# A change to a kernel

A Trainium2 kernel in raw Bass. Each change is traced through the code before it is run; then its result is given, and at the end why.

## The reference

~~~python
import numpy as np
import jax
import jax.numpy as jnp
def _softmax(x, axis=-1):
    return jax.nn.softmax(x, axis=axis)
def _gelu(x):
    return jax.nn.gelu(x, approximate=True)
def _silu(x):
    return jax.nn.silu(x)
def _sigmoid(x):
    return jax.nn.sigmoid(x)
def _layernorm(x, axis=-1, eps=1e-05):
    m = jnp.mean(x, axis=axis, keepdims=True)
    v = jnp.var(x, axis=axis, keepdims=True)
    return (x - m) / jnp.sqrt(v + eps)
def _scatter_add(tgt, idx, src, axis=0):
    return tgt.at[idx].add(src)
def _segment_sum(src, seg, n):
    return jax.ops.segment_sum(src, seg, n)
kernel_name = 'mk_adj_preln_d1_adj_r2_48ab88'
def setup_inputs(seed: int=0):
    np.random.seed(seed)
    _w = jnp.asarray
    def _rec_inputs():
        import jax
        import jax.numpy as jnp
        _gk = jax.random.key(seed)
        x = -0.0005207 + 1.001 * jax.random.normal(jax.random.fold_in(_gk, 1), (8192, 128), jnp.float32)
        _w = (1.0 + jnp.arange(8192, dtype=jnp.float32)) ** (-0.5)
        _w = _w / _w.mean()
        _pij = jnp.clip(0.00195312 * _w[:, None] * _w[None, :], 0.0, 1.0)
        _a = jax.random.uniform(jax.random.fold_in(_gk, 2), (8192, 8192)) < _pij
        adj = _a.astype(jnp.int32)
        return (x, adj)
    x, adj = _rec_inputs()
    def _L0_gnn_setup():
        import jax, jax.numpy as jnp
        import numpy as np
        ALPHA = 0.2
        NEG_INF = -9000000000000000.0
        key = jax.random.key(seed)
        k1, k2, k3, k4 = jax.random.split(key, 4)
        N, F_in, F_out = (4096, 128, 128)
        x = jax.random.normal(k1, (N, F_in), dtype=jnp.float32)
        adj = jax.random.randint(k2, (N, N), 0, 2, dtype=jnp.int32)
        W = jax.random.normal(k3, (F_in, F_out), dtype=jnp.float32) * (1.0 / np.sqrt(F_in))
        a = jax.random.normal(k4, (2 * F_out, 1), dtype=jnp.float32) * 0.05
        return {'x': x, 'adj': adj, 'W': W, 'a': a}
    _L0_gnn_all = _L0_gnn_setup()
    _L0_gnn_in = {k: v for k, v in _L0_gnn_all.items() if k in ('W', 'a')}
    del _L0_gnn_all
    return {'x': x, 'adj': adj, 'L0_gnn_W': _L0_gnn_in['W'], 'L0_gnn_a': _L0_gnn_in['a']}
def reference(x, adj, L0_gnn_W, L0_gnn_a):
    import jax
    import jax.numpy as jnp
    def _L0_gnn_ref(x, adj, W, a):
        import jax, jax.numpy as jnp
        import numpy as np
        ALPHA = 0.2
        NEG_INF = -9000000000000000.0
        h = x @ W
        F_out = h.shape[1]
        a1 = a[:F_out, 0]
        a2 = a[F_out:, 0]
        s1 = h @ a1
        s2 = h @ a2
        e = jax.nn.leaky_relu(s1[:, None] + s2[None, :], negative_slope=ALPHA)
        scores = jnp.where(adj > 0, e, NEG_INF)
        attention = jax.nn.softmax(scores, axis=1)
        h_prime = attention @ h
        return jax.nn.elu(h_prime)
    h = jnp.maximum(_layernorm(x, axis=-1), 0.0)
    x = x + _L0_gnn_ref(h, adj, L0_gnn_W, L0_gnn_a)
    return x
_drawn_inputs = setup_inputs
def setup_inputs(seed=0):
    import zlib
    import numpy as np
    out = dict(_drawn_inputs(seed))
    spreads = {}
    factors = {}
    for name, (base, spread) in spreads.items():
        noise = np.random.default_rng([zlib.crc32(name.encode()), seed]).standard_normal(out[name].shape)
        drawn = base * np.exp(spread * noise) if base else spread * noise
        out[name] = jnp.asarray(drawn.astype(out[name].dtype))
    for name, factor in factors.items():
        out[name] = (out[name] * factor).astype(out[name].dtype)
    return out
~~~

## The kernel

This version passes the check below.

~~~python
import concourse.bass as bass
from concourse import mybir
from contextlib import ExitStack
dt = mybir.dt
ALU = mybir.AluOpType
ACT = mybir.ActivationFunctionType
AX = mybir.AxisListType
RMAX = bass.bass_isa.ReduceOp.max
ALPHA = 0.2
EPS = 1e-5
TWO, SIGN = 0x40, 0x80
EDGE = TWO | SIGN
TWO4, SIGN4 = TWO * 0x01010101, SIGN * 0x01010101
FP16_TOP = 32768.0
def build(nc, x, adj, W, a, out):
    N, F = x.shape
    P = 128
    NB = N // P
    NQ = 4
    QC = N // NQ
    NH = 2
    CC = QC // NH
    NS = 4
    NT = CC // 128
    NK = 4
    NJ = NH * NT * NK
    NI = NB // 2
    CH = 2 * NH
    R = F + 1
    UW = 2 * R + 6
    CW = CC // 4
    G = NJ // NK
    XP = 4
    GP = G // XP
    f32, f16, u32 = dt.float32, dt.float16, dt.uint32
    x_tiles = x.rearrange("(n l m r) f -> n m l r f", l=4, m=32, r=2)
    x_quarters = x.rearrange("(g i p m) f -> g p i m f", g=NQ, p=P, m=GP)
    out_tiles = out.rearrange("(n l m r) f -> n m l r f", l=4, m=32, r=2)
    adj_view = adj.rearrange("(n l s e r) (g c) -> g r s n e l c", l=4, s=NS, e=8, r=2, g=NQ)
    ctx = ExitStack()
    with ctx:
        def sb(name, shape, d):
            return ctx.enter_context(nc.sbuf_tensor(name, shape, d))
        def bank(name):
            return ctx.enter_context(nc.psum_tensor(name, [P, 512], f32))
        def sem(name):
            return ctx.enter_context(nc.semaphore(name))
        raw = sb("raw", [P, CH * NS * CC], dt.int32)
        edge = sb("edge", [P, NH, NS * CC], dt.uint8)
        code = sb("code", [P, NH, NS * CC], dt.int8)
        minus = sb("minus", [P, NH, NS * CW], u32)
        plus = sb("plus", [P, NH, NS * CW], u32)
        uv = sb("uv", [P, NJ, 2 * UW], f16)
        s2row = sb("s2row", [P, QC], f32)
        s1bias = sb("s1bias", [P, NB, NS], f32)
        s1_now = sb("s1_now", [P, 2, NS], f32)
        a_plus = sb("a_plus", [P, NB], f32)
        a_now = sb("a_now", [P, 2], f32)
        a_minus = sb("a_minus", [P, NB], f32)
        h_bound = sb("h_bound", [P, 1], f32)
        mean_h = sb("mean_h", [P, F], f32)
        scaled_plus = sb("scaled_plus", [P, 2, 2 * R], f32)
        both = sb("both", [P, 2, 2 * R], f32)
        empty = sb("empty", [P, 2], f32)
        den = sb("den", [P, 2], f32)
        rden = sb("rden", [P, 2], f32)
        rscale = sb("rscale", [P, 2], f32)
        ident = sb("ident", [P, P], f32)
        w_sb = sb("w_sb", [P, F], f32)
        a_sb = sb("a_sb", [P, 2], f32)
        wa_rep = sb("wa_rep", [P, 2, 32], f32)
        colsum = sb("colsum", [P, G], f32)
        colmean = sb("colmean", [P, 1], f32)
        s1col = sb("s1col", [P, NB], f32)
        small = sb("small", [P, 13], f32)
        hn_t_high = sb("hn_t_high", [P, G // 2, NK * P], f32)
        bexp = sb("bexp", [P, 2, NJ], f32)
        bscaled = sb("bscaled", [P, 2, NJ], f32)
        uv_more = sb("uv_more", [P, 2, NK, F], f32)
        zmax = sb("zmax", [P, 3, NB], f32)
        hn = sb("hn", [P, 4, NQ, F], f32)
        slot_words = NS * CC
        raw_slot = [raw[:, q * slot_words:(q + 1) * slot_words].rearrange("p (s c) -> p s c", s=NS)
                    for q in range(CH)]
        raw_rows = [raw[:, q * slot_words:(q + 1) * slot_words].rearrange("p (s c) -> p s c", s=2)
                    for q in range(CH)]
        uv_flat = uv[:, :, :].rearrange("p j c -> p (j c)")
        x_sb = uv_flat[:, 0:2 * NB * F].bitcast(f32).rearrange("p (i g m f) -> p i g m f", i=XP, g=NQ, f=F)
        low_start = 3 * NJ // 4 * 2 * UW
        hn_t_low = uv_flat[:, low_start:low_start + N].bitcast(f32).rearrange("p (m n) -> p m n", n=NK * P)
        hn_t = [hn_t_low[:, m, :] for m in range(G // 2)] + [hn_t_high[:, m, :] for m in range(G // 2)]
        hn_t_parts = [t[:, GP * i:GP * (i + 1), :] for t in (hn_t_low, hn_t_high[:, :, :]) for i in range(2)]
        ring2 = [t[:, :, :].rearrange("p i c -> p (i c)")[:, 0:NK * F].rearrange("p (k f) -> p k f", f=F)
                 for t in (scaled_plus, both)]
        uv32 = [[hn[:, 0, :, :], hn[:, 1, :, :]], [hn[:, 2, :, :], hn[:, 3, :, :]], ring2,
                [uv_more[:, w, :, :] for w in range(2)]]
        UVR = len(uv32)
        fallback, y, ymin, yexp, positive, xres, result = [
            hn[:, i // 2, 2 * (i % 2):2 * (i % 2) + 2, :] for i in range(7)]
        early = uv_flat[:, low_start - N:low_start].bitcast(f32)
        sel = early[:, 0:NQ * P].rearrange("p (g q a) -> p g q a", g=NQ, q=NQ)
        ln = early[:, NQ * P:NQ * P + 8 * NB].rearrange("p (i b) -> p i b", b=NB)
        stats = early[:, NQ * P + 8 * NB:NQ * P + 14 * NB].rearrange("p (b i) -> p b i", i=6)
        s1_turned = early[:, NQ * P + 14 * NB:NQ * P + 22 * NB].rearrange("p (t a) -> p t a", a=32)
        later = NQ * P + 22 * NB
        w_t, w_sq, colmean_rep, ones = [early[:, later + P * i:later + P * (i + 1)] for i in range(4)]
        sums = uv_more[:, :, :, :].rearrange("p w k f -> p (w k f)")[:, 0:2 * R]\
            .rearrange("p (i c) -> p i c", c=R)
        s2_turned = uv_flat[:, 0:2 * NJ * 32].bitcast(f32).rearrange("p (j a) -> p j a", a=32)
        edge_words = [edge[:, h, :].bitcast(u32) for h in range(NH)]
        code_words = [code[:, h, :].bitcast(u32) for h in range(NH)]
        acc_plus = [bank(f"acc_plus{i}") for i in range(2)]
        acc_minus = [bank(f"acc_minus{i}") for i in range(2)]
        work = [bank(f"work{i}") for i in range(4)]
        s2_ps = [acc_plus[0], acc_minus[0]]
        s1_ps = acc_plus[1]
        misc_ps = acc_minus[1]
        mean_ps = acc_minus[1][:, 0:F]
        s1b_ps = acc_minus[1][:, 512 - NS * NB:512]
        x_started = [sem(f"x_started{g}") for g in range(NQ)]
        x_landed = {i: sem(f"x_landed{i}") for i in range(1, XP)}
        w_landed = sem("w_landed")
        adj_landed = [sem(f"adj_landed{q}") for q in range(CH)]
        adj_landed_pool = [sem(f"adj_landed_pool{q}") for q in range(CH)]
        ident_ready = sem("ident_ready")
        ones_ready = sem("ones_ready")
        weights_step = sem("weights_step")
        pe_weights = sem("pe_weights")
        bound_root = sem("bound_root")
        stats_step = sem("stats_step")
        var_ready = sem("var_ready")
        root_ready = sem("root_ready")
        hn_act = sem("hn_act")
        scaled = sem("scaled")
        hn_pool = sem("hn_pool")
        turned = sem("turned")
        evac_dve = sem("evac_dve")
        evac_act = sem("evac_act")
        s1_mm = sem("s1_mm")
        s1_transposed = sem("s1_transposed")
        s1_spread_mm = sem("s1_spread_mm")
        s1bias_ready = sem("s1bias_ready")
        s2_mm = sem("s2_mm")
        s2_copied = sem("s2_copied")
        s1col_ready = sem("s1col_ready")
        minus_one = sem("minus_one")
        s2_step = sem("s2_step")
        s2max_ready = sem("s2max_ready")
        bexp_ready = sem("bexp_ready")
        aexp_ready = sem("aexp_ready")
        mean_step = sem("mean_step")
        mean_mm = sem("mean_mm")
        rstd_ready = sem("rstd_ready")
        s2_maxima = sem("s2_maxima")
        s2_turned_parts = sem("s2_turned_parts")
        bscaled_ready = sem("bscaled_ready")
        den_ready = sem("den_ready")
        h_mm = sem("h_mm")
        uv32_ready = sem("uv32_ready")
        high_ready = sem("high_ready")
        low_pool = sem("low_pool")
        low_dve = sem("low_dve")
        edge_dve = sem("edge_dve")
        signs_ready = sem("signs_ready")
        s1_fetched = sem("s1_fetched")
        code_ready = sem("code_ready")
        code_turned = sem("code_turned")
        masks_ready = sem("masks_ready")
        chunk_summed = sem("chunk_summed")
        pair_factors = sem("pair_factors")
        plus_scaled = sem("plus_scaled")
        both_added = sem("both_added")
        sums_ready = sem("sums_ready")
        finish_step = sem("finish_step")
        elu_exp = sem("elu_exp")
        xres_landed = sem("xres_landed")
        result_ready = sem("result_ready")
        result_stored = sem("result_stored")
        FINISH_STEPS = 9
        POOL_GROUPS = (2, 3, 6, 7, 10, 11, 14, 15)
        DVE_EVACS = (11, 13, 15)
        LOW_DVE = (0, 2, 4, 14)
        block = ctx.enter_context(nc.Block())
        def parity(n, q):
            return q % 2 if isinstance(n, int) and n == 0 else q // NH
        def half(n, q):
            return q // 2 if isinstance(n, int) and n == 0 else q % NH
        def load_first(eng, q):
            for s in range(NS):
                for g in range(NQ):
                    eng.dma_start(raw_slot[q][32 * g:32 * g + 32, s, :],
                                  adj_view[g, q % 2, s, 0, :, :, CC * (q // 2):CC * (q // 2 + 1)])\
                        .then_inc(adj_landed[q], 16)
        def load_rows(eng, n, q, landed):
            for s in range(2):
                for g in (0, 2, 1, 3):
                    eng.dma_start(raw_rows[q][32 * g:32 * g + 32, s, :],
                                  adj_view[g, q // 2, 2 * (q % 2) + s, n, :, :, :]).then_inc(landed, 16)
        def load_x(eng, i, quarters, landed):
            for g in quarters:
                eng.dma_start(x_sb[:, i, g, :, :], x_quarters[g, :, i, :, :])\
                    .then_inc(landed, 16)
        def by_set(gr):
            return hn_t_parts[gr // GP].rearrange("f t (k n) -> f k t n", k=NK)[:, gr % GP, :, :]\
                .rearrange("f t (g b) -> f t g b", g=NQ)
        def by_node(bank_):
            return bank_[:, :].rearrange("f (g t b) -> f t g b", g=NQ, t=NK)
        def by_quarter(row, i):
            return row.rearrange("p (g t) -> p g t", g=NQ)[:, :, NK * XP * i:NK * XP * (i + 1)]
        def pool_groups(gr):
            return len([g for g in POOL_GROUPS if g <= gr])
        def wait_normalised(eng, gr):
            eng.wait_ge(hn_act, gr + 1 - pool_groups(gr))
            if pool_groups(gr):
                eng.wait_ge(hn_pool, pool_groups(gr))
        def evacs_dve(gr):
            return len([g for g in DVE_EVACS if g <= gr])
        def wait_evacuated(eng, gr):
            if evacs_dve(gr):
                eng.wait_ge(evac_dve, evacs_dve(gr))
            if gr + 1 > evacs_dve(gr):
                eng.wait_ge(evac_act, gr + 1 - evacs_dve(gr))
        def lows_dve(gr):
            return len([g for g in LOW_DVE if g <= gr])
        def lows_pool(gr):
            return 2 * (gr + 1) - lows_dve(gr)
        def low_part(eng, gr, w):
            lo = uv[:, NK * gr:NK * gr + NK, UW * w + R:UW * w + R + F]
            hi = uv[:, NK * gr:NK * gr + NK, UW * w:UW * w + F]
            return eng.tensor_tensor(lo, uv32[gr % UVR][w], hi, ALU.subtract)
        @block.sync
        def _(sp):
            for g in range(NQ):
                load_x(sp, 0, (g,), x_started[g])
            sp.dma_start(w_sb[:, :], W).then_inc(w_landed, 16)
            for i in range(2):
                sp.dma_start(a_sb[:, i:i + 1], a[i * F:(i + 1) * F, :]).then_inc(w_landed, 16)
            for i in range(1, XP):
                load_x(sp, i, range(NQ), x_landed[i])
            for q in range(CH):
                load_first(sp, q)
            for q in range(CH):
                sp.wait_ge(edge_dve, q + 1)
                load_rows(sp, 1, q, adj_landed[q])
            sp.wait_ge(low_pool, lows_pool(G - 1))
            sp.wait_ge(low_dve, lows_dve(G - 1))
            sp.dma_start(xres[:, :, :], x_tiles[0, :, :, :, :]).then_inc(xres_landed, 16)
            with sp.Fori(2, NI) as n:
                sp.wait_ge(result_ready, n - 1)
                sp.dma_start(out_tiles[n - 2, :, :, :, :], result[:, :, :])\
                    .then_inc(result_stored, 16)
                sp.dma_start(xres[:, :, :], x_tiles[n - 1, :, :, :, :]).then_inc(xres_landed, 16)
            sp.wait_ge(result_ready, NI - 1)
            sp.dma_start(out_tiles[NI - 2, :, :, :, :], result[:, :, :]).then_inc(result_stored, 16)
            sp.dma_start(xres[:, :, :], x_tiles[NI - 1, :, :, :, :]).then_inc(xres_landed, 16)
            sp.wait_ge(result_ready, NI)
            sp.dma_start(out_tiles[NI - 1, :, :, :, :], result[:, :, :]).then_inc(result_stored, 16)
            sp.wait_ge(result_stored, 16 * NI)
        @block.gpsimd
        def _(pool):
            pool.memset(ident[:, :], 0.0).then_inc(ident_ready, 1)
            pool.wait_ge(ident_ready, 1)
            pool.affine_select(out=ident[:, :], in_=ident[:, :], compare_op=ALU.not_equal, fill=1.0,
                               base=0, pattern=[[-1, P]], channel_multiplier=1).then_inc(ident_ready, 1)
            pool.wait_ge(ident_ready, 2)
            for g in range(NQ):
                for q in range(NQ):
                    pool.tensor_copy(sel[:, g, q, :], ident[:, 32 * g:32 * g + 32]).then_inc(ident_ready, 1)
            for i, gr in enumerate(POOL_GROUPS):
                def along(row):
                    return ln[:, row, NQ * gr:NQ * gr + NQ].rearrange("p (g o) -> p g o", o=1)\
                        .to_broadcast([P, NQ, F])
                pool.wait_ge(rstd_ready, gr // GP + 1)
                if gr >= 4:
                    pool.wait_ge(turned, gr - 3)
                pool.tensor_tensor(hn[:, gr % 4, :, :], x_sb[:, gr // GP, :, gr % GP, :], along(7), ALU.mult)\
                    .then_inc(scaled, 1)
                pool.wait_ge(scaled, i + 1)
                pool.tensor_tensor(hn[:, gr % 4, :, :], hn[:, gr % 4, :, :], along(3), ALU.add)\
                    .then_inc(hn_pool, 1)
            def refill(n, q):
                pool.wait_ge(edge_dve, CH * n + q - CH + 1)
                load_rows(pool, n, q, adj_landed_pool[q])
            pool.wait_ge(s2_step, 1)
            pool.partition_all_reduce(small[:, 1:2], small[:, 0:1], P, RMAX).then_inc(s2max_ready, 1)
            for gr in range(G):
                for w in range(1 if gr in LOW_DVE else 2):
                    pool.wait_ge(high_ready, 2 * gr + w + 1)
                    low_part(pool, gr, w).then_inc(low_pool, 1)
            with pool.Fori(2, NI) as n:
                for q in range(CH):
                    refill(n, q)
        @block.scalar
        def _(act):
            def signs(n, q, groups):
                c = CH * n + q
                h, slot = half(n, q), q % 2
                looped = not isinstance(n, int)
                if groups[0] == 0 and (looped or c >= 2):
                    act.wait_ge(code_turned, c - 1)
                    if looped and q % NH == 0:
                        act.wait_ge(s1_fetched, 2 * n - 3 + parity(n, q))
                for s in groups:
                    bias = s1_now[:, parity(n, q), s:s + 1] if looped else s1bias_at(n, q, s)
                    act.activation(code[:, slot, s * CC:(s + 1) * CC], s2row[:, h * CC:(h + 1) * CC],
                                   ACT.Sign, bias=bias).then_inc(signs_ready, 1)
            def fetch_s1(n, par):
                act.activation(s1_now[:, par:par + 1, :], s1bias[:, bass.ds(2 * n + par, 1), :], ACT.Copy)\
                    .then_inc(s1_fetched, 1)
            def chunk(n, q):
                signs(n, q, range(NS))
            def s1bias_at(n, q, s):
                b = 2 * n + parity(n, q)
                return s1bias[:, bass.ds(b, 1), s:s + 1].rearrange("p b s -> p (b s)")
            def scale_plus(pair, par):
                first = isinstance(pair, int) and pair == 0
                act.wait_ge(chunk_summed, CH * pair + (3 + par if first else NH * par + NH))
                act.wait_ge(pair_factors, pair + 1)
                act.activation(scaled_plus[:, par, :], acc_plus[par][:, 0:2 * R], ACT.Copy,
                               scale=a_now[:, par:par + 1]).then_inc(plus_scaled, 1)
            def fetch_factors(pair):
                act.activation(a_now[:, :], a_plus[:, bass.ds(2 * pair, 2)], ACT.Copy)\
                    .then_inc(pair_factors, 1)
            def elu_exponential(pair):
                act.wait_ge(finish_step, FINISH_STEPS * pair + 8)
                act.activation(yexp[:, :, :], ymin[:, :, :], ACT.Exp).then_inc(elu_exp, 1)
            def root(i):
                part = slice(i * NB // XP, (i + 1) * NB // XP)
                act.wait_ge(var_ready, i + 1)
                act.activation(ln[:, 2, part], ln[:, 1, part], ACT.Sqrt).then_inc(root_ready, 1)
            def normalise(gr):
                act.wait_ge(rstd_ready, gr // GP + 1)
                if gr >= 4:
                    act.wait_ge(turned, gr - 3)
                for g in range(NQ):
                    b = NQ * gr + g
                    ins = act.activation(hn[:, gr % 4, g, :], x_sb[:, gr // GP, g, gr % GP, :], ACT.Identity,
                                         scale=ln[:, 7, b:b + 1], bias=ln[:, 3, b:b + 1])
                ins.then_inc(hn_act, 1)
            def evacuate(gr):
                act.wait_ge(turned, gr + 1)
                act.activation(by_set(gr), by_node(work[gr % 4]), ACT.Relu,
                               accum_out=colsum[:, gr:gr + 1]).then_inc(evac_act, 1)
            def s2_rows(i):
                act.wait_ge(s2_mm, i + 1)
                act.activation(s2row[:, 512 * i:512 * (i + 1)].rearrange("p (m b k) -> p m k b", k=NK, b=32),
                               s2_ps[i % 2][:, :].rearrange("p (m k b) -> p m k b", k=NK, b=32),
                               ACT.Copy).then_inc(s2_copied, 1)
            root(0)
            for gr in range(G):
                if gr not in POOL_GROUPS:
                    normalise(gr)
                if gr % GP == 1 and gr // GP + 1 < XP:
                    root(gr // GP + 1)
                if gr == 4:
                    act.wait_ge(weights_step, 4)
                    act.activation(small[:, 3:4], small[:, 2:3], ACT.Sqrt, scale=float(F)).then_inc(bound_root, 1)
                if gr >= 2 and gr - 2 not in DVE_EVACS:
                    evacuate(gr - 2)
                if gr in (10, 14):
                    s2_rows(gr // 4 - 2)
            act.wait_ge(minus_one, 1)
            for gr in (G - 2, G - 1):
                if gr not in DVE_EVACS:
                    evacuate(gr)
            act.wait_ge(s1bias_ready, 1)
            act.wait_ge(s2_copied, 2)
            signs(0, 0, (0,))
            s2_rows(2)
            act.activation(small[:, 12:13], small[:, 7:8], ACT.Exp)
            s2_rows(3)
            signs(0, 0, (1,))
            def high_parts(gr):
                for w in range(2):
                    act.wait_ge(uv32_ready, 2 * gr + w + 1)
                    act.activation(uv[:, NK * gr:NK * gr + NK, UW * w:UW * w + F],
                                   uv32[gr % UVR][w], ACT.Copy).then_inc(high_ready, 1)
            act.wait_ge(s2_turned_parts, XP)
            act.wait_ge(s2_step, 3)
            act.activation(bexp[:, 0, :], s2_turned[:, :, 0], ACT.Exp, bias=small[:, 4:5]).then_inc(bexp_ready, 1)
            act.activation(bexp[:, 1, :], s2_turned[:, :, 0], ACT.Exp, bias=small[:, 5:6],
                           scale=ALPHA).then_inc(bexp_ready, 1)
            signs(0, 0, (2, 3))
            high_parts(0)
            signs(0, 1, (0,))
            high_parts(1)
            signs(0, 1, (1,))
            high_parts(2)
            signs(0, 1, (2, 3))
            high_parts(3)
            high_parts(4)
            signs(0, 2, (0,))
            high_parts(5)
            signs(0, 2, (1, 2))
            high_parts(6)
            signs(0, 2, (3,))
            high_parts(7)
            high_parts(8)
            signs(0, 3, (0, 1))
            high_parts(9)
            signs(0, 3, (2,))
            high_parts(10)
            signs(0, 3, (3,))
            high_parts(11)
            signs(1, 0, (0,))
            high_parts(12)
            signs(1, 0, (1,))
            high_parts(13)
            signs(1, 0, (2,))
            high_parts(14)
            high_parts(15)
            signs(1, 0, (3,))
            act.wait_ge(s2_step, 6)
            act.activation(a_plus[:, :], zmax[:, 1, :], ACT.Exp).then_inc(aexp_ready, 1)
            act.activation(a_minus[:, :], zmax[:, 2, :], ACT.Exp).then_inc(aexp_ready, 1)
            act.wait_ge(aexp_ready, 1)
            fetch_factors(0)
            signs(1, 1, (0,))
            scale_plus(0, 0)
            signs(1, 1, (1, 2, 3))
            scale_plus(0, 1)
            chunk(1, 2)
            chunk(1, 3)
            elu_exponential(0)
            def iteration(n):
                fetch_factors(n - 1)
                scale_plus(n - 1, 0)
                fetch_s1(n, 0)
                chunk(n, 0)
                chunk(n, 1)
                fetch_s1(n, 1)
                chunk(n, 2)
                scale_plus(n - 1, 1)
                chunk(n, 3)
                elu_exponential(n - 1)
            with act.Fori(2, NI) as n:
                iteration(n)
            act.wait_ge(plus_scaled, NB - 2)
            fetch_factors(NI - 1)
            scale_plus(NI - 1, 0)
            scale_plus(NI - 1, 1)
            elu_exponential(NI - 1)
        @block.vector
        def _(dve):
            dve.memset(ones[:, :], 1.0).then_inc(ones_ready, 1)
            dve.memset(small[:, 7:8], -1.0).then_inc(minus_one, 1)
            step = [0]
            def after(ins):
                step[0] += 1
                ins.then_inc(stats_step, 1)
                dve.wait_ge(stats_step, step[0])
            def variances(i):
                part = slice(i * NB // XP, (i + 1) * NB // XP)
                if i:
                    dve.wait_ge(x_landed[i], 16 * NQ)
                for g in range(NQ):
                    if i == 0:
                        dve.wait_ge(x_started[g], 16)
                    for m in range(GP * i, GP * (i + 1)):
                        ins = dve.bn_stats(stats[:, NQ * m + g, :], x_sb[:, m // GP, g, m % GP, :])
                after(ins)
                mean_e, m2_e = stats[:, part, 1], stats[:, part, 2]
                mean_o, m2_o = stats[:, part, 4], stats[:, part, 5]
                dve.tensor_tensor(ln[:, 4, part], mean_e, mean_o, ALU.subtract)
                dve.tensor_tensor(ln[:, 5, part], m2_e, m2_o, ALU.add)
                after(dve.tensor_tensor(ln[:, 0, part], mean_e, mean_o, ALU.add))
                dve.tensor_scalar(ln[:, 5, part], ln[:, 5, part], 1.0 / F, EPS, ALU.mult, ALU.add)
                after(dve.scalar_tensor_tensor(ln[:, 6, part], ln[:, 4, part], 0.25, ln[:, 4, part],
                                               ALU.mult, ALU.mult))
                dve.tensor_tensor(ln[:, 1, part], ln[:, 6, part], ln[:, 5, part], ALU.add).then_inc(var_ready, 1)
            def inverse_roots(i):
                part = slice(i * NB // XP, (i + 1) * NB // XP)
                dve.wait_ge(root_ready, i + 1)
                after(dve.reciprocal(ln[:, 3, part], ln[:, 2, part]))
                after(dve.tensor_tensor(ln[:, 4, part], ln[:, 3, part], ln[:, 3, part], ALU.mult))
                after(dve.scalar_tensor_tensor(ln[:, 5, part], ln[:, 4, part], -0.5, ln[:, 1, part],
                                               ALU.mult, ALU.mult))
                after(dve.scalar_tensor_tensor(ln[:, 7, part], ln[:, 5, part], 1.5, ln[:, 3, part],
                                               ALU.add, ALU.mult))
                dve.scalar_tensor_tensor(ln[:, 3, part], ln[:, 0, part], -0.5, ln[:, 7, part],
                                         ALU.mult, ALU.mult).then_inc(rstd_ready, 1)
            def evacuate(groups):
                for gr in groups:
                    dve.wait_ge(turned, gr + 1)
                    dve.tensor_scalar(by_set(gr), by_node(work[gr % 4]), 0.0, None, ALU.max, ALU.add,
                                      accum_out=colsum[:, gr:gr + 1]).then_inc(evac_dve, 1)
            def weights():
                dve.wait_ge(w_landed, 48)
                dve.tensor_tensor(w_sq, w_sb[:, :], w_sb[:, :], ALU.mult).then_inc(weights_step, 1)
                dve.wait_ge(pe_weights, 1)
                dve.tensor_copy(w_t, misc_ps[:, 0:F]).then_inc(weights_step, 1)
            def weights_end():
                dve.wait_ge(ones_ready, 1)
                dve.wait_ge(pe_weights, 3)
                for i in range(2):
                    ins = dve.tensor_scalar(wa_rep[:, i, :], ones[:, 0:32], misc_ps[:, 128 + i:129 + i], None,
                                            ALU.mult)
                ins.then_inc(weights_step, 1)
                dve.reduce_max(small[:, 2:3], misc_ps[:, 256:256 + F], AX.X).then_inc(weights_step, 1)
            def bound():
                dve.wait_ge(bound_root, 1)
                dve.tensor_scalar(h_bound[:, :], small[:, 3:4], 1e-30, None, ALU.max).then_inc(weights_step, 1)
                dve.wait_ge(weights_step, 5)
                dve.reciprocal(small[:, 6:7], h_bound[:, :]).then_inc(weights_step, 1)
            def s1_turn(i):
                dve.wait_ge(s1_mm, i + 1)
                if i:
                    dve.wait_ge(s1_spread_mm, i)
                for n in range(2):
                    for r in range(2):
                        rows = s1_ps[:, :].rearrange("p (n l s e r) -> p n r s e l", n=2, l=4, s=NS, r=2)
                        t = 2 * NS * n + NS * r
                        ins = dve.transpose(s1_turned[:, t:t + NS, :].rearrange("p s (e l) -> p s e l", l=4),
                                            rows[:, n, r, :, :, :])
                ins.then_inc(s1_transposed, 1)
            def s1_copy(i):
                dve.wait_ge(s1_spread_mm, i + 1)
                dve.tensor_copy(by_quarter(s1bias[:, :, :].rearrange("p b s -> p (b s)"), i),
                                by_quarter(s1b_ps, i)).then_inc(s1bias_ready, 1)
            def s2_largest(i):
                dve.wait_ge(s2_copied, i + 1)
                dve.reduce_max(small[:, 8 + i:9 + i], s2row[:, 512 * i:512 * (i + 1)], AX.X).then_inc(s2_maxima, 1)
            def s2_turn(i):
                if i == 0:
                    wait_normalised(dve, GP - 1)
                dve.transpose(s2_turned[:, 16 * i:16 * (i + 1), :].rearrange("p (t k) a -> p t k a", k=NK),
                              s2row[:, 512 * i:512 * (i + 1)].rearrange("p (t b k) -> p t k b", b=32, k=NK))\
                    .then_inc(s2_turned_parts, 1)
            def denominators(h):
                sets = slice(NJ // NH * h, NJ // NH * (h + 1))
                for w in range(2):
                    dve.tensor_scalar(uv[:, sets, UW * w + F], bexp[:, w, sets], FP16_TOP, None,
                                      ALU.mult).then_inc(den_ready, 1)
                dve.wait_ge(den_ready, 4 * h + 2)
                for w in range(2):
                    dve.scalar_tensor_tensor(uv[:, sets, UW * w + R + F], bexp[:, w, sets], FP16_TOP,
                                             uv[:, sets, UW * w + F], ALU.mult, ALU.subtract)\
                        .then_inc(den_ready, 1)
            def constants():
                dve.wait_ge(s1bias_ready, XP)
                for s in range(NS):
                    rows = slice(32 * s, 32 * s + 32)
                    ins = dve.tensor_copy(s1col[rows, :], s1bias[rows, :, s])
                ins.then_inc(s1col_ready, 1)
                dve.wait_ge(s1col_ready, 1)
                dve.tensor_scalar(zmax[:, 0, :], s1col[:, :], small[:, 1:2], None, ALU.add).then_inc(s2_step, 1)
                dve.wait_ge(s2_step, 4)
                dve.tensor_scalar(zmax[:, 1, :], zmax[:, 0, :], 1.0 - ALPHA, 0.0, ALU.mult, ALU.min)\
                    .then_inc(s2_step, 1)
                dve.tensor_scalar(zmax[:, 2, :], zmax[:, 0, :], ALPHA - 1.0, 0.0, ALU.mult, ALU.min)\
                    .then_inc(s2_step, 1)
            def first_edges(q):
                dve.wait_ge(adj_landed[q], 256)
                if q >= 2:
                    dve.wait_ge(code_ready, q - 1)
                dve.tensor_scalar(edge[:, q % 2, :], raw_slot[q].rearrange("p s c -> p (s c)"),
                                  0.0, float(EDGE), ALU.is_gt, ALU.mult).then_inc(edge_dve, 1)
            def edges(n, par):
                for s2 in range(2):
                    q = 2 * par + s2
                    if isinstance(n, int) and n == 1:
                        dve.wait_ge(adj_landed[q], 384)
                    else:
                        dve.wait_ge(adj_landed_pool[q], 128 * n - 128)
                    if s2 == 0:
                        dve.wait_ge(code_ready, CH * n + 2 * par)
                    dve.tensor_scalar(edge[:, :, 2 * s2 * CC:(2 * s2 + 2) * CC].rearrange("p h (s c) -> p s h c", c=CC),
                                      raw_rows[q].rearrange("p s (h c) -> p s h c", c=CC),
                                      0.0, float(EDGE), ALU.is_gt, ALU.mult).then_inc(edge_dve, 1)
            def codes(n, q):
                c = CH * n + q
                slot = q % 2
                dve.wait_ge(edge_dve, c + 1 if isinstance(n, int) and n == 0 else CH * n + q // 2 * 2 + 2)
                dve.wait_ge(signs_ready, NS * c + NS)
                dve.scalar_tensor_tensor(code_words[slot], code_words[slot], TWO4, edge_words[slot],
                                         ALU.bitwise_xor, ALU.bitwise_and).then_inc(code_ready, 1)
            def masks(n, q, first=False):
                c = CH * n + q
                slot = q % 2
                dve.wait_ge(code_ready, c + 1)
                if not first:
                    dve.wait_ge(chunk_summed, c - 1)
                dve.transpose(plus[:, slot, :].rearrange("p (t s a) -> p s t a", s=NS, a=32),
                              code_words[slot].rearrange("p (s t b) -> p s t b", s=NS, b=32))\
                    .then_inc(code_turned, 1)
                dve.wait_ge(code_turned, c + 1)
                dve.tensor_scalar(minus[:, slot, :], plus[:, slot, :], SIGN4, 1,
                                  ALU.bitwise_and, ALU.logical_shift_right).then_inc(masks_ready, 1)
            def chunk(n, q):
                codes(n, q)
                masks(n, q)
            def add_minus(b, par):
                dve.wait_ge(plus_scaled, b + 1)
                dve.scalar_tensor_tensor(both[:, par, :], acc_minus[par][:, 0:2 * R], a_minus[:, bass.ds(b, 1)],
                                         scaled_plus[:, par, :], ALU.mult, ALU.add).then_inc(both_added, 1)
                dve.wait_ge(both_added, b + 1)
                dve.tensor_tensor(sums[:, par, :], both[:, par, 0:R], both[:, par, R:2 * R],
                                  ALU.add).then_inc(sums_ready, 1)
            def finish(pair, first=False):
                base = FINISH_STEPS * pair
                if not first:
                    dve.wait_ge(result_ready, pair)
                dve.wait_ge(sums_ready, 2 * pair + 2)
                dve.tensor_scalar(empty[:, :], sums[:, :, F], 0.0, None, ALU.is_equal).then_inc(finish_step, 1)
                dve.scalar_tensor_tensor(den[:, :], sums[:, :, F], 0.0, sums[:, :, F],
                                         ALU.is_equal, ALU.add).then_inc(finish_step, 1)
                dve.wait_ge(finish_step, base + 2)
                dve.reciprocal(rden[:, :], den[:, :]).then_inc(finish_step, 1)
                for par in range(2):
                    dve.tensor_scalar(fallback[:, par, :], mean_h[:, :], empty[:, par:par + 1], None,
                                      ALU.mult).then_inc(finish_step, 1)
                dve.wait_ge(finish_step, base + 3)
                dve.tensor_scalar(rscale[:, :], rden[:, :], h_bound[:, :], None, ALU.mult).then_inc(finish_step, 1)
                dve.wait_ge(finish_step, base + 6)
                for par in range(2):
                    ins = dve.scalar_tensor_tensor(y[:, par, :], sums[:, par, 0:F], rscale[:, par:par + 1],
                                                   fallback[:, par, :], ALU.mult, ALU.add)
                ins.then_inc(finish_step, 1)
                dve.wait_ge(finish_step, base + 7)
                dve.tensor_scalar(ymin[:, :, :], y[:, :, :], 0.0, None, ALU.min).then_inc(finish_step, 1)
            def put_result(pair, first=False):
                base = FINISH_STEPS * pair
                dve.wait_ge(xres_landed, 16 * pair + 16)
                dve.scalar_tensor_tensor(positive[:, :, :], y[:, :, :], 0.0, xres[:, :, :],
                                         ALU.max, ALU.add).then_inc(finish_step, 1)
                dve.wait_ge(finish_step, base + 9)
                dve.wait_ge(elu_exp, pair + 1)
                if not first:
                    dve.wait_ge(result_stored, 16 * pair)
                dve.scalar_tensor_tensor(result[:, :, :], yexp[:, :, :], -1.0, positive[:, :, :],
                                         ALU.add, ALU.add).then_inc(result_ready, 1)
            variances(0)
            inverse_roots(0)
            weights()
            variances(1)
            inverse_roots(1)
            weights_end()
            variances(2)
            bound()
            inverse_roots(2)
            variances(3)
            inverse_roots(3)
            s2_largest(0)
            s2_turn(0)
            s1_turn(0)
            evacuate((11,))
            s1_copy(0)
            first_edges(0)
            evacuate((13,))
            s2_largest(1)
            s2_turn(1)
            evacuate((15,))
            first_edges(1)
            s2_largest(2)
            s2_turn(2)
            s2_largest(3)
            dve.wait_ge(s2_maxima, XP)
            dve.reduce_max(small[:, 0:1], small[:, 8:12], AX.X).then_inc(s2_step, 1)
            s2_turn(3)
            dve.wait_ge(s2max_ready, 1)
            dve.tensor_scalar(small[:, 4:5], small[:, 1:2], -1.0, None, ALU.mult).then_inc(s2_step, 1)
            dve.tensor_scalar(small[:, 5:6], small[:, 1:2], -ALPHA, None, ALU.mult).then_inc(s2_step, 1)
            s1_turn(1)
            wait_evacuated(dve, G - 1)
            dve.reduce_sum(colmean[:, :], colsum[:, :], AX.X).then_inc(mean_step, 1)
            dve.wait_ge(mean_step, 1)
            dve.tensor_scalar(colmean_rep, ones[:, :], colmean[:, :], 1.0 / N,
                              ALU.mult, ALU.mult).then_inc(mean_step, 1)
            s1_copy(1)
            dve.wait_ge(bexp_ready, 2)
            dve.wait_ge(weights_step, 6)
            for w in range(2):
                dve.tensor_scalar(bscaled[:, w, :], bexp[:, w, :], small[:, 6:7], FP16_TOP,
                                  ALU.mult, ALU.mult).then_inc(bscaled_ready, 1)
            dve.wait_ge(bscaled_ready, 2)
            def scaled_factors(gr):
                dve.wait_ge(h_mm, gr + 1)
                if gr >= UVR:
                    dve.wait_ge(low_pool, lows_pool(gr - UVR))
                    dve.wait_ge(low_dve, lows_dve(gr - UVR))
                h4 = work[gr % 4][:, :].rearrange("p (k f) -> p k f", k=NK)
                for w in range(2):
                    factor = bscaled[:, w, NK * gr:NK * gr + NK].rearrange("p (k o) -> p k o", o=1)\
                        .to_broadcast([P, NK, F])
                    dve.tensor_tensor(uv32[gr % UVR][w], h4, factor, ALU.mult).then_inc(uv32_ready, 1)
            def low(gr):
                dve.wait_ge(high_ready, 2 * gr + 2)
                low_part(dve, gr, 1).then_inc(low_dve, 1)
            scaled_factors(0)
            s1_turn(2)
            codes(0, 0)
            denominators(0)
            low(0)
            scaled_factors(1)
            masks(0, 0, first=True)
            s1_copy(2)
            s1_turn(3)
            scaled_factors(2)
            scaled_factors(3)
            low(2)
            s1_copy(3)
            scaled_factors(4)
            codes(0, 1)
            low(4)
            scaled_factors(5)
            dve.wait_ge(mean_mm, 1)
            dve.tensor_copy(mean_h[:, :], mean_ps).then_inc(mean_step, 1)
            masks(0, 1, first=True)
            scaled_factors(6)
            first_edges(2)
            scaled_factors(7)
            dve.wait_ge(h_mm, G // 2)
            denominators(1)
            scaled_factors(8)
            codes(0, 2)
            scaled_factors(9)
            masks(0, 2)
            first_edges(3)
            scaled_factors(10)
            constants()
            scaled_factors(11)
            scaled_factors(12)
            codes(0, 3)
            scaled_factors(13)
            masks(0, 3)
            scaled_factors(14)
            scaled_factors(15)
            low(14)
            edges(1, 0)
            codes(1, 0)
            masks(1, 0)
            dve.wait_ge(aexp_ready, 2)
            add_minus(0, 0)
            add_minus(1, 1)
            def iteration(n, first=False):
                if not first:
                    edges(n, 0)
                    chunk(n, 0)
                chunk(n, 1)
                edges(n, 1)
                chunk(n, 2)
                if not first:
                    add_minus(2 * n - 1, 1)
                finish(n - 1, first=first)
                chunk(n, 3)
                put_result(n - 1, first=first)
                add_minus(2 * n, 0)
            iteration(1, first=True)
            with dve.Fori(2, NI) as n:
                iteration(n)
            add_minus(NB - 1, 1)
            finish(NI - 1)
            put_result(NI - 1)
        @block.tensor
        def _(pe):
            pe.wait_ge(w_landed, 48)
            pe.wait_ge(ident_ready, 2)
            pe.transpose(misc_ps[:, 0:F], w_sb[:, :], ident[:, :]).then_inc(pe_weights, 1)
            pe.wait_ge(weights_step, 2)
            pe.matmul(misc_ps[:, 256:256 + F], ones[:, :], w_sq, start=True, stop=True)\
                .then_inc(pe_weights, 1)
            pe.matmul(misc_ps[:, 128:130], w_t, a_sb[:, :], start=True, stop=True).then_inc(pe_weights, 1)
            def quarters_of(i):
                part = hn_t_low if i < 2 else hn_t_high[:, :, :]
                sets = part.rearrange("f m (k g b) -> f g (m k) b", k=NK, g=NQ)
                nodes = part.rearrange("f m (k g b) -> f g m b k", k=NK, g=NQ)
                first = GP * (i % 2)
                return sets[:, :, NK * first:NK * (first + GP), :], nodes[:, :, first:first + GP, :, :]
            def s2_along(i):
                wait_evacuated(pe, GP * i + GP - 1)
                if i >= 2:
                    pe.wait_ge(s2_copied, i - 1)
                for g in range(NQ):
                    ins = pe.matmul(s2_ps[i % 2][32 * g:32 * g + 32, :], wa_rep[:, 1, :],
                                    quarters_of(i)[0][:, g, :, :], start=True, stop=True)
                ins.then_inc(s2_mm, 1)
            def s1_along(i):
                if i:
                    pe.wait_ge(s1_transposed, i)
                for g in range(NQ):
                    ins = pe.matmul(s1_ps[32 * g:32 * g + 32, :], wa_rep[:, 0, :],
                                    quarters_of(i)[1][:, g, :, :, :], start=True, stop=True)
                ins.then_inc(s1_mm, 1)
            def s1_spread(i):
                pe.wait_ge(s1_transposed, i + 1)
                if i:
                    pe.wait_ge(s1bias_ready, i)
                pe.wait_ge(ident_ready, 2 + NQ * NQ)
                for g in range(NQ):
                    ins = pe.matmul(by_quarter(s1b_ps, i)[:, g, :], sel[:, g, :, :].rearrange("p q a -> p (q a)"),
                                    s1_turned[:, :, 0], start=True, stop=True)
                ins.then_inc(s1_spread_mm, 1)
            def h_group(gr):
                if gr >= 4:
                    pe.wait_ge(uv32_ready, 2 * gr - 6)
                for k in range(NK):
                    ins = pe.matmul(work[gr % 4][:, P * k:P * (k + 1)], hn_t[gr][:, P * k:P * (k + 1)],
                                    w_sb[:, :], start=True, stop=True)
                ins.then_inc(h_mm, 1)
            for gr in range(G):
                wait_normalised(pe, gr)
                if gr >= 4:
                    wait_evacuated(pe, gr - 4)
                for k in range(NQ):
                    ins = pe.transpose(work[gr % 4][:, P * k:P * (k + 1)], hn[:, gr % 4, k, :], ident[:, :])
                ins.then_inc(turned, 1)
                if gr == GP + 2:
                    pe.wait_ge(weights_step, 4)
                if gr == 9:
                    s1_along(0)
                if gr == 11:
                    s1_spread(0)
                if gr in (7, 11, 15):
                    s2_along(gr // GP - 1)
            s2_along(3)
            h_group(0)
            s1_along(1)
            h_group(1)
            h_group(2)
            s1_spread(1)
            s1_along(2)
            h_group(3)
            s1_spread(2)
            s1_along(3)
            plus8 = [plus[:, i, :].bitcast(dt.float8e4).rearrange("p (t i k) -> p t k i", t=NT, k=NK)
                     for i in range(2)]
            minus8 = [minus[:, i, :].bitcast(dt.float8e4).rearrange("p (t i k) -> p t k i", t=NT, k=NK)
                      for i in range(2)]
            def products(par, slot, gr):
                for k in range(NK):
                    j = NK * gr + k
                    ends = dict(start=(j == 0), stop=(j == NJ - 1))
                    pe.matmul(acc_plus[par][:, 0:2 * R], plus8[slot][:, gr % NT, k, :], uv[:, j, 0:2 * R], **ends)
                    ins = pe.matmul(acc_minus[par][:, 0:2 * R], minus8[slot][:, gr % NT, k, :],
                                    uv[:, j, UW:UW + 2 * R], **ends)
                return ins
            def chunk(n, q):
                pe.wait_ge(masks_ready, CH * n + q + 1)
                pe.ldweights(uv[:, 0, 0:P], tile_position=(0, 0))
                for t in range(NT):
                    ins = products(q // NH, q % 2, NT * (q % NH) + t)
                ins.then_inc(chunk_summed, 1)
            pe.wait_ge(s2_copied, XP)
            BEHIND = 4
            def first_products(par, gr):
                pe.wait_ge(low_pool, lows_pool(gr))
                pe.wait_ge(low_dve, lows_dve(gr))
                if gr % NT == 0:
                    pe.wait_ge(den_ready, 4 * (gr // NT) + 4)
                    pe.wait_ge(masks_ready, 2 * (gr // NT) + par + 1)
                ins = products(par, par, gr)
                if gr % NT == NT - 1:
                    ins.then_inc(chunk_summed, 1)
            for first in range(0, G, NT):
                for gr in range(first, first + BEHIND):
                    if gr + 4 < G:
                        h_group(gr + 4)
                    first_products(0, gr)
                    if gr == 1:
                        s1_spread(3)
                if first == 0:
                    pe.wait_ge(mean_step, 2)
                    pe.wait_ge(s1bias_ready, XP)
                    pe.matmul(mean_ps, colmean_rep, w_sb[:, :], start=True, stop=True).then_inc(mean_mm, 1)
                    pe.wait_ge(mean_step, 3)
                for gr in range(first + BEHIND, first + NT):
                    if gr + 4 < G:
                        h_group(gr + 4)
                    first_products(0, gr)
                    first_products(1, gr - BEHIND)
                for gr in range(first + NT - BEHIND, first + NT):
                    first_products(1, gr)
            with pe.Fori(1, NI) as n:
                for q in range(CH):
                    if q % NH == 0:
                        pe.wait_ge(both_added, 2 * n + q // NH - 1)
                    chunk(n, q)
_INS = ['x', 'adj', 'L0_gnn_W', 'L0_gnn_a']
def kernel(**inputs):
    import numpy as _np
    import concourse.bacc as _bacc
    from concourse.bass_utils import run_bass_kernel_spmd as _run
    nc = _bacc.Bacc("TRN2", target_bir_lowering=False, num_devices=1)
    arrays, args = {}, []
    for name in _INS:
        arr = _np.ascontiguousarray(inputs[name])
        arrays[f"in_{name}_dram"] = arr
        args.append(nc.dram_tensor(f"in_{name}_dram", arr.shape, mybir.dt.from_np(arr.dtype),
                                   kind="ExternalInput").ap())
    args.append(nc.dram_tensor("out_dram", tuple(inputs['x'].shape), dt.float32, kind="ExternalOutput").ap())
    build(nc, *args)
    r = _run(nc, [arrays], core_ids=[0])
    return r.results[0]["out_dram"]
~~~

## The check

Each version is built for the chip and then run in the instruction-level simulator with its race detector on. The run must end, and the outputs must be finite and agree with the reference within bounds. A version can fail by a data race, a semaphore race, a deadlock, NaN or inf, wrong values, a read of memory that it has not written, or a refusal by the build. The simulator fills memory that was never written with NaN and refuses most reads of bytes that still belong to an earlier tile. The race detector takes semaphore waits and drains, with what follows from them, as order. Queue order serves between TensorE's matmuls and transposes, except in the row-tile case below; on another engine it does not order a compute instruction's write after an earlier compute instruction's read, whatever the distance. It also counts as data races, when nothing orders them, two engines on one PSUM bank and 32-partition quadrant, reads included; two matmuls from different row tiles of one tiling mode into one bank and quadrant; and two Pool instructions in which different Q7 cores both read or both write the same 16 partitions, the cores being counted from each operand's start partition. A wait on an engine's compute instruction covers its earlier compute instructions. Most reads of SBUF or PSUM bytes last written under another tensor's name are refused, padding included.

## Change 1, to the kernel above

~~~diff
--- before.py
+++ after.py
@@ -157,6 +157,7 @@
         den_ready = sem("den_ready")
         h_mm = sem("h_mm")
         uv32_ready = sem("uv32_ready")
+        uv32_act = sem("uv32_act")
         high_ready = sem("high_ready")
         low_pool = sem("low_pool")
         low_dve = sem("low_dve")
@@ -180,6 +181,7 @@
         POOL_GROUPS = (2, 3, 6, 7, 10, 11, 14, 15)
         DVE_EVACS = (11, 13, 15)
         LOW_DVE = (0, 2, 4, 14)
+        ACT_SCALES = (1, 3, 5, 7, 9, 11, 13, 15)
         block = ctx.enter_context(nc.Block())
         def parity(n, q):
             return q % 2 if isinstance(n, int) and n == 0 else q // NH
@@ -224,6 +226,15 @@
             return len([g for g in LOW_DVE if g <= gr])
         def lows_pool(gr):
             return 2 * (gr + 1) - lows_dve(gr)
+        def scales_act(gr):
+            return len([g for g in ACT_SCALES if g <= gr])
+        def wait_scaled(eng, gr):
+            eng.wait_ge(uv32_ready, 2 * (gr + 1) - scales_act(gr))
+            if scales_act(gr):
+                eng.wait_ge(uv32_act, scales_act(gr))
+        def wait_lows(eng, gr):
+            eng.wait_ge(low_pool, lows_pool(gr))
+            eng.wait_ge(low_dve, lows_dve(gr))
         def low_part(eng, gr, w):
             lo = uv[:, NK * gr:NK * gr + NK, UW * w + R:UW * w + R + F]
             hi = uv[:, NK * gr:NK * gr + NK, UW * w:UW * w + F]
@@ -371,8 +382,20 @@
             s2_rows(3)
             signs(0, 0, (1,))
             def high_parts(gr):
+                if gr in ACT_SCALES:
+                    act.wait_ge(bscaled_ready, 2)
+                    act.wait_ge(h_mm, gr + 1)
+                    if gr >= UVR:
+                        wait_lows(act, gr - UVR)
+                    for k in range(NK):
+                        ins = act.activation(uv32[gr % UVR][1][:, k, :], work[gr % 4][:, P * k:P * (k + 1)], ACT.Copy,
+                                             scale=bscaled[:, 1, NK * gr + k:NK * gr + k + 1])
+                    ins.then_inc(uv32_act, 1)
                 for w in range(2):
-                    act.wait_ge(uv32_ready, 2 * gr + w + 1)
+                    if w and gr in ACT_SCALES:
+                        act.wait_ge(uv32_act, scales_act(gr))
+                    else:
+                        act.wait_ge(uv32_ready, 2 * gr + w + 1 - scales_act(gr - 1))
                     act.activation(uv[:, NK * gr:NK * gr + NK, UW * w:UW * w + F],
                                    uv32[gr % UVR][w], ACT.Copy).then_inc(high_ready, 1)
             act.wait_ge(s2_turned_parts, XP)
@@ -676,10 +699,9 @@
             def scaled_factors(gr):
                 dve.wait_ge(h_mm, gr + 1)
                 if gr >= UVR:
-                    dve.wait_ge(low_pool, lows_pool(gr - UVR))
-                    dve.wait_ge(low_dve, lows_dve(gr - UVR))
+                    wait_lows(dve, gr - UVR)
                 h4 = work[gr % 4][:, :].rearrange("p (k f) -> p k f", k=NK)
-                for w in range(2):
+                for w in range(1 if gr in ACT_SCALES else 2):
                     factor = bscaled[:, w, NK * gr:NK * gr + NK].rearrange("p (k o) -> p k o", o=1)\
                         .to_broadcast([P, NK, F])
                     dve.tensor_tensor(uv32[gr % UVR][w], h4, factor, ALU.mult).then_inc(uv32_ready, 1)
@@ -792,7 +814,7 @@
                 ins.then_inc(s1_spread_mm, 1)
             def h_group(gr):
                 if gr >= 4:
-                    pe.wait_ge(uv32_ready, 2 * gr - 6)
+                    wait_scaled(pe, gr - 4)
                 for k in range(NK):
                     ins = pe.matmul(work[gr % 4][:, P * k:P * (k + 1)], hn_t[gr][:, P * k:P * (k + 1)],
                                     w_sb[:, :], start=True, stop=True)
~~~

### Trace

1. Hunks in order.
 - New semaphore `uv32_act`.
 - `ACT_SCALES` is the eight odd groups.
 - Helpers: `scales_act`, `wait_scaled` (on `uv32_ready` and `uv32_act`), and `wait_lows` (on `low_pool` and `low_dve`).
 - `high_parts(gr)` on ScalarE: for odd `gr`, four ACTIVATE Copies read PSUM `work[gr % 4]` and `bscaled[:, 1, ...]`, write `uv32[gr % UVR][1]`, and the last increments `uv32_act`. The waits before the two fp16 copies get new thresholds.
 - `scaled_factors(gr)` on VectorE: for odd `gr` only w = 0 is computed, from the whole of `work[gr % 4]`. Its two low waits become `wait_lows`.
 - `h_group(gr)` on TensorE: `uv32_ready` at `2 * gr - 6` becomes `wait_scaled(pe, gr - 4)`.

2. Semaphore arithmetic. `uv32_ready` now rises by 2 for even groups and 1 for odd ones: totals 2, 3, 5, 6 after groups 0, 1, 2, 3, and 24 after group 15. `wait_scaled(pe, 0)` gives 2. For group 1 it gives 2·2 − 1 = 3 and `uv32_act` 1; for group 15 it gives 32 − 8 = 24 and `uv32_act` 8. These match. The VectorE is the only incrementer of `uv32_ready` and ScalarE the only one of `uv32_act`.

3. Thresholds in `high_parts`. The expression is `2 * gr + w + 1 - scales_act(gr - 1)`. gr=0 gives 1, 2. gr=1, w=0 gives 3 − 0 = 3, the value after group 1's only VectorE product; w=1 waits `uv32_act` 1. gr=2 gives 5 − 1 = 4 and then 5, and gr=15, w=0 gives 31 − 7 = 24. All are exact, so each fp16 copy waits for its own source.

4. Operands of the new ACTIVATEs. Each reads a [128, 128] fp32 slice of one PSUM bank, takes a [128, 1] fp32 pointer as scale, and writes fp32 SBUF. ScalarE may read PSUM, and `scale_plus` has the same form with ACT.Copy. `bscaled` comes from the VectorE and is covered by `act.wait_ge(bscaled_ready, 2)`. Four k slices cover all of `uv32[..][1]`, and 4·gr + k reaches 63, the last column. No unwritten byte arises.

5. Can the ring slot still be in use when ScalarE writes it? For gr=5, slot 1 was read by group 1's low parts. `wait_lows(act, 1)` waits `low_pool` ≥ 4 − 1 = 3 and `low_dve` ≥ 1, which are both low parts of group 1, done on Pool. ScalarE's own fp16 read of that slot precedes those low parts through `high_ready`. For gr=1 the slot is `hn[:, 3]`, last read by TensorE transposes; `h_mm` ≥ 2 covers TensorE's earlier work. The write is ordered.

6. Can TensorE overwrite `work[1]` too early? `h_group(5)` waits `uv32_ready` 3 and `uv32_act` 1, so both readers of group 1 have finished. That write is ordered against each reader.

7. Are the two readers of the bank ordered against each other? VectorE reads all four k blocks of `work[1]`, partitions 0 to 127, in `scaled_factors(1)`, after `dve.wait_ge(h_mm, gr + 1)`, i.e. 2. ScalarE reads the same bank and the same four quadrants in `high_parts(1)`, after `act.wait_ge(bscaled_ready, 2)` and `act.wait_ge(h_mm, gr + 1)`, also 2; `wait_lows` is skipped as 1 < 4. The wait for `uv32_ready` 3, which would put ScalarE after VectorE's product, stands below the loop, before the fp16 copy w=0.

8. Does an earlier wait order the pair indirectly? On VectorE before `scaled_factors(1)`: `scaled_factors(0)`, `s1_turn(2)`, `codes(0, 0)` with `signs_ready` 4, `denominators(0)`, and `low(0)` with `high_ready` 2. The last one covers ScalarE only through `high_parts(0)`, ahead of the new read. On ScalarE before `high_parts(1)`: `high_parts(0)` waits `uv32_ready` 2, which is group 0, and `signs(0, 1, (0,))` waits nothing since c = 1 is below 2. So neither VectorE's group 1 product precedes ScalarE's read, nor the reverse.

9. How close are they in time? `high_ready` reaches 2 when `high_parts(0)` ends. VectorE then does `low(0)` and starts `scaled_factors(1)`; ScalarE does one `signs` pass and starts reading `work[1]`. Overlap is plausible, and in any case no order exists. The Trainium skill's PSUM page says two engines on one bank and quadrant collide, reads against reads included, raising `PSUM_COLLISION` with wrong data for the readers. The check counts this as a data race.

10. The pattern recurs in a middle trip. At gr=7, both engines wait `h_mm` 8 and the lows of group 3, and ScalarE's last `uv32_ready` wait was for group 6 (threshold 14 − 3 = 11), so group 7's VectorE product is not covered. At gr=15, ScalarE has waited only for group 14's 23, while VectorE's product of group 15 makes 24. The bank `work[3]` is shared the same way.

11. Could the moved work deadlock before that? `h_group(5)` needs `uv32_act` 1, and ScalarE reaches it after `signs(0, 1, (0,))`. `scaled_factors(5)` needs `h_mm` 6, which TensorE posts after `first_products(0, 0)`, needing `masks(0, 0)`, which VectorE issues after `scaled_factors(1)`. `low(2)` needs `high_parts(2)`, which needs VectorE's group 2 product issued earlier. `low(4)` needs `high_parts(4)`, behind `high_parts(3)`, whose `h_mm` 4 comes from `h_group(3)` before the product loop. `codes(0, 1)` needs `signs_ready` 8, complete before `high_parts(3)`. `mean_mm` comes after `h_group(7)`, which needs `uv32_act` 2 from `high_parts(3)`. No cycle appears.

12. Weighing. Counts, slots, operands and progress hold. The one fault found is the unordered pair of reads of `work[1]` by VectorE and ScalarE, certain as a missing order on every schedule and met at group 1, the first odd group. The forecast is a data race as a PSUM bank conflict.

Verdict before the run: it fails with a data race (chance of passing: 4 in 100).

### Result

The version failed with a data race.

~~~text
PsumBankConflict: PSUM bank conflict (core 0): DVE READ(work1) and the earlier Activation READ(work1) both use PSUM bank 5, partitions 0-31, and nothing orders them: the earlier instruction is Activation instruction #68 and engine DVE is only synchronized with Activation instructions through #63.
Prior Instruction I-615 : ACT Activation out=[dt.float32@hn_set+1920:[[2048, 128], [1, 128]]] in=[dt.float32@work1_set+384:[[512, 128], [1, 128]], 0, dt.float32@bscaled_set+71:[[128, 128], [1, 1]], 0] func=ActivationFunctionType.Copy  update:S[uv32_act]++1
Current Instruction I-1110 : DVE TensorTensor wait:S[h_mm]>=2 out=[dt.float32@hn_set+1024:[[2048, 128], [1, 512]]] in=[dt.float32@work1_set:[[512, 128], [1, 512]], dt.float32@bscaled_set+4:[[128, 128], [1, 4], [0, 128]]] op=AluOpType.mult  update:S[uv32_ready]++1
~~~

## Trying a fix

Step 7 already found this fault. The message pairs ScalarE's k = 3 read of `work1` (offset 384, `bscaled` offset 71) with VectorE's `h_mm` >= 2 product. The `uv32_ready` 3 wait must precede the loop, and the expression in `gr` cures all eight odd groups.

~~~diff
--- before.py
+++ after.py
@@ -386,4 +386,5 @@
                     act.wait_ge(bscaled_ready, 2)
                     act.wait_ge(h_mm, gr + 1)
+                    act.wait_ge(uv32_ready, 2 * gr + 1 - scales_act(gr - 1))
                     if gr >= UVR:
                         wait_lows(act, gr - UVR)
~~~

The count is 3 for group 1, 6 for group 3 and 24 for group 15, each reached by that group's single VectorE product, so ScalarE reads the bank only afterwards. TensorE's next write, and hence VectorE's next read, already follows through `wait_scaled`. Deadlock is the new risk, but that product needs no `uv32_act` of its own group, and the fp16 copy made the same wait anyway. A hidden fault elsewhere is the remaining doubt. Chance of passing: 93 in 100.

The patched version passed the check.

The run confirms that the added wait orders the two readers in all eight odd groups and deadlocks nothing; the patched version was not run on a chip. It cures the fault, and ScalarE keeps the moved products. The wait gives up the overlap of the two reads, and also the order in which ScalarE reads the bank first. The cause's "must precede the loop" is too strong: a VectorE wait on `uv32_act` would order the pair too.

## Why change 1 failed

The PSUM page gives the rule: two engines on one bank and quadrant at the same time collide, reads against reads included. A shared wait on `h_mm` orders neither reader against the other. In the original kernel VectorE alone read these banks for the scaling, so TensorE's wait on `uv32_ready` sufficed. A chip run whose reads overlap would be harmed (not run).

The trace in hindsight. Step 7 decided it, by placing the `uv32_ready` 3 wait below ScalarE's reads; step 8 closed the indirect paths, and the message's #63 against #68 agrees with its account of `high_ready`. The message settles the pair for group 1 alone; that groups 7 and 15 had the same fault follows from the code, and no message names them. The patched version bears out step 11: it only adds, earlier within `high_parts(gr)`, the wait that the fp16 copy w=0 makes anyway, and it ends. The failing version asks for no more order than that, so it had no deadlock hidden behind the race.

To carry over. When some of the reads of a PSUM bank move to a second engine and both engines touch a common quadrant of it, check that one engine's reads wait, directly or through other waits, for the other's to finish, since a shared wait on the producing matmul alone leaves the two readers unordered.
